# A change to a kernel

A Trainium2 kernel in Tile. Each change is traced through the code before it is run; then its result is given, and at the end why.

## The inputs

From the reference program:

~~~python
kernel_name = 'mk_conv_preact_d2_conv_nchw256_0e73cd'
~~~

The reference program's inputs, by name, type and shape:

~~~text
x: float32 [2, 256, 128, 128]
L0_conv_off_w1: float32 [18, 256, 3, 3]
L0_conv_def_w1: float32 [256, 1, 3, 3]
L0_conv_bw1: float32 [256]
L0_conv_bb1: float32 [256]
L0_conv_off_w2: float32 [18, 256, 3, 3]
L0_conv_def_w2: float32 [256, 1, 3, 3]
L0_conv_bw2: float32 [256]
L0_conv_bb2: float32 [256]
L0_conv_off_w3: float32 [18, 256, 3, 3]
L0_conv_def_w3: float32 [256, 1, 3, 3]
L0_conv_bw3: float32 [256]
L0_conv_bb3: float32 [256]
L0_conv_conv_w: float32 [256, 256, 1, 1]
L0_conv_conv_b: float32 [256]
L0_conv_n1_w: float32 [256]
L0_conv_n1_b: float32 [256]
L0_conv_n2_w: float32 [256]
L0_conv_n2_b: float32 [256]
L0_conv_mlp_w1: float32 [512, 256]
L0_conv_mlp_b1: float32 [512]
L0_conv_mlp_w2: float32 [256, 512]
L0_conv_mlp_b2: float32 [256]
L1_conv_weight: float32 [256, 256, 3, 3]
L1_conv_bias: float32 [256]
L1_conv_Wp: float32 [1]
L1_conv_Wn: float32 [1]
~~~

## The kernel

This version passes the check below. Parts that the changes do not touch are left out, as marked.

~~~python
from contextlib import ExitStack
import concourse.bass as bass
import concourse.tile as tile
from concourse import mybir
from concourse._compat import with_exitstack
from concourse.masks import make_identity
F32 = mybir.dt.float32
I32 = mybir.dt.int32
U32 = mybir.dt.uint32
AF = mybir.ActivationFunctionType
ALU = mybir.AluOpType
AX = mybir.AxisListType
PSUM = bass.MemoryType.PSUM
DRAM = bass.MemoryType.DRAM
P = 128
W = 128
C = 256
KC = C // P
HID = 512
MC = HID // P
R = 4
NG = R * W
DILS = (1, 9, 12)
NTAP = 27
NOFF = 2 * NTAP
NZ = NTAP * 18
ZG = 8
ZRING = 40
LN_EPS = 1e-6
GN_EPS = 1e-5
REACH = 3
LIMIT = float(REACH)
RI, CI = 2, 10
TR, TC = RI + 2 * REACH, CI + 2 * REACH
NT = -(-(W + 2 * REACH) // CI)
WT = NT * CI + 2 * REACH
AO = 9
# ... lines 38 to 44 stand in the diff
THR_HI = 3277.0 / 2.0**16
THR_LO = THR - THR_HI
THR_HALF_ULP = 2.0**-29
@with_exitstack
def conv_preact_kernel(ctx: ExitStack, tc: tile.TileContext, t: dict, out: bass.AP):
    nc = tc.nc
    x = t["x"]
    NB, _, H, _ = x.shape
    HW = H * W
    NGRP = H // R
    NR = (H + 2 * REACH) // RI
    HT = NR * RI + 2 * REACH
    const = ctx.enter_context(tc.tile_pool(name="const", bufs=1))
# ... lines 58 to 61 left out
    mhalf = const.tile([P, NG // 32], F32, name="mhalf")
    nc.vector.memset(mhalf, -0.5)
    mean_w = const.tile([P, P], F32, name="mean_w")
    nc.vector.memset(mean_w, 1.0 / C)
    def load(name, shape, src):
        tl = const.tile(shape, F32, name=name)
        nc.sync.dma_start(tl, src)
        return tl
    gmask = load("gmask", [P, P], t["gmask"])
    convw = load("convw", [P, KC, C], t["convw"].rearrange("(k p) o -> p k o", p=P))
    w1 = load("w1", [P, KC, HID], t["w1"].rearrange("(k p) o -> p k o", p=P))
    w2 = load("w2", [P, MC, C], t["w2"].rearrange("(k p) o -> p k o", p=P))
    defw = load("defw", [P, KC, NTAP], t["defw"].rearrange("(k p) t -> p k t", p=P))
    bw = load("bw", [P, 3, KC], t["bw"])
    bb = load("bb", [P, 3, KC], t["bb"])
    b1 = load("b1", [P, MC], t["b1"])
    b2 = load("b2", [P, KC], t["b2"])
    convb = load("convb", [P, KC], t["convb"])
    n1w = load("n1w", [P, KC], t["n1w"])
    n1b = load("n1b", [P, KC], t["n1b"])
    n2w = load("n2w", [P, KC], t["n2w"])
    n2b = load("n2b", [P, KC], t["n2b"])
    l1b = load("l1b", [P, KC], t["l1b"])
    def dram(name, shape):
        return [scratch.tile(shape, F32, name=f"{name}{b}", tag=f"{name}{b}") for b in range(NB)]
    table = dram("table", [HT * WT, C])
    NPAIR = H // RI + 1
    hats = dram("hats", [NOFF // 6, NPAIR, NH, RI * W])
    offd = dram("offd", [H, W, NOFF])
    g12d = dram("g12d", [C, HW])
    x1d = dram("x1d", [C, HW])
    yd = scratch.tile([3, C, HW], F32, name="yd")
    stats2 = [
        const.tile([P, KC, NGRP, 6], F32, name=f"stats2_{b}", tag=f"stats2_{b}") for b in range(NB)
    ]
    def group_norm(stats, name, psum):
# ... lines 98 to 100 left out
        mean = const.tile([P, KC], F32, name=f"{name}_mean", tag=f"{name}_mean")
        rstd = const.tile([P, KC], F32, name=f"{name}_rstd", tag=f"{name}_rstd")
        pm = psum()
        nc.tensor.matmul(pm[:, 0:KC], lhsT=gmask, rhs=mv[:, :, 0], start=True, stop=True)
        nc.vector.tensor_copy(mean, pm[:, 0:KC])
        d = small.tile([P, KC], F32, name="gnd", tag="gnd")
        nc.vector.tensor_tensor(d, mv[:, :, 0], mean, ALU.subtract)
        nc.vector.tensor_tensor(d, d, d, ALU.mult)
        nc.vector.tensor_tensor(d, d, mv[:, :, 1], ALU.add)
        pv = psum()
        nc.tensor.matmul(pv[:, 0:KC], lhsT=gmask, rhs=d, start=True, stop=True)
        var = small.tile([P, KC], F32, name="gnvar", tag="gnvar")
        nc.vector.tensor_scalar(var, pv[:, 0:KC], GN_EPS, None, ALU.add)
# ... lines 114 to 120 stand in the diff
    amax = const.tile([P, NB * (H // ZG)], F32, name="amax")
    def phase_a(b, pool, psum, k):
        mean, rstd = gn1[b]
        tv = table[b].rearrange("(y x) c -> y x c", x=WT)
        zero = k["zero"]
        for y0, y1 in ((0, 2 * REACH), (2 * REACH + H, HT)):
            for yy in range(y0, y1):
                for x0 in range(0, WT, P):
                    n = min(P, WT - x0)
                    nc.sync.dma_start(tv[yy, x0 : x0 + n, :], zero[0:n])
        for x0, x1 in ((0, 2 * REACH), (2 * REACH + W, WT)):
            for xx in range(x0, x1):
                nc.sync.dma_start(tv[2 * REACH : 2 * REACH + H, xx, :], zero[0:H])
        zr = k["zr"]
        def columns(g):
            xt = pool.tile([P, KC, R, W], F32, name="xa", tag="xa", bufs=3)
            nc.sync.dma_start(
                xt, x[b].rearrange("(k p) h w -> p k h w", p=P)[:, :, g * R : (g + 1) * R, :]
            )
            for c in range(KC):
                normalise(xt[:, c], xt[:, c], mean[:, c : c + 1], rstd[:, c : c + 1])
            ts = pool.tile([P, R, C], F32, name="ts", tag="ts", bufs=2)
            for h in range(R // 2):
                tp = psum.tile([P, 512], F32, name="tpa", tag="tp", bufs=2)
                for j in range(2):
                    for c in range(KC):
                        nc.tensor.transpose(
                            tp[:, (j * KC + c) * P : (j * KC + c + 1) * P],
                            xt[:, c, 2 * h + j, :],
                            ident,
                        )
                nc.scalar.copy(ts[:, 2 * h : 2 * h + 2, :].rearrange("p r c -> p (r c)"), tp)
            nc.sync.dma_start(
                tv[2 * REACH + g * R : 2 * REACH + (g + 1) * R, 2 * REACH : 2 * REACH + W, :]
# ... lines 155 to 157 left out
            for r in range(R):
                pz = psum.tile([P, 512], F32, name="pz", tag="pz", bufs=2)
                for c in range(KC):
                    nc.tensor.matmul(
                        pz[:, 0:NZ],
                        lhsT=xt[:, c, r, :],
# ... lines 164 to 167 left out
                (nc.scalar.copy if r % 2 else nc.vector.tensor_copy)(
                    zr[:, (g * R + r) % ZRING, :], pz[:, 0:NZ]
                )
        def offsets(G):
            po = psum.tile([P, 512], F32, name="po", tag="po", bufs=1)
            pov = po[:, 0 : ZG * NOFF].rearrange("p (r n) -> p r n", n=NOFF)
            todo = []
            for br, dil in enumerate(DILS):
                for tap in (4, 0, 1, 2, 3, 5, 6, 7, 8):
                    ky, kx = tap // 3 - 1, tap % 3 - 1
                    y = max(G * ZG, -ky * dil)
                    y1 = min((G + 1) * ZG, H - ky * dil)
                    while y < y1:
                        s = (y + ky * dil) % ZRING
                        n = min(y1 - y, ZRING - s)
                        todo.append((br, tap, k["dxs"].index(kx * dil), y - G * ZG, s, n))
                        y += n
            for i, (br, tap, dx, r0, s, n) in enumerate(todo):
                z0 = (br * 9 + tap) * 18
                nc.tensor.matmul(
                    pov[:, r0 : r0 + n, br * 18 : br * 18 + 18],
# ... lines 189 to 191 left out
                    stop=i == len(todo) - 1,
# ... lines 193 to 207 left out
        def make_hats(g, offs, r0):
            pp = psum.tile([P, 512], F32, name="pp", tag="pp", bufs=1)
            for r in range(R):
                nc.tensor.transpose(pp[0:NOFF, r * W : (r + 1) * W], offs[:, r0 + r, :], ident)
            pl = k["planes"][g % 2]
            nc.vector.tensor_copy(pl[0:NOFF, :], pp[0:NOFF, :])
            for q in range(NOFF // 6):
                ph = psum.tile([P, 512], F32, name="ph", tag="ph", bufs=2)
                nc.tensor.matmul(
                    ph[0:NH],
                    lhsT=k["hatw"][0:NPLANE, q * NH : (q + 1) * NH],
# ... lines 219 to 222 left out
                hb = pool.tile([P, NG], F32, name="hb", tag="hb", bufs=4)
                nc.scalar.activation(hb[0:NH], ph[0:NH], AF.Abs)
                nc.vector.tensor_scalar(hb[0:NH], hb[0:NH], 1.0, 1.0, ALU.min, ALU.subtract)
                odd = pair_parity(q)
                r = 0
                while r < R:
                    j, i = divmod(g * R + r + odd, RI)
                    n = RI - i if i else (R - r) // RI * RI or R - r
                    if n < RI:
                        nc.sync.dma_start(
                            hats[b][q, j, :, i * W : (i + n) * W],
                            hb[0:NH, r * W : (r + n) * W],
                        )
                    else:
                        nc.sync.dma_start(
                            hats[b][q, j : j + n // RI].rearrange("j h n -> h j n"),
                            hb[0:NH, r * W : (r + n) * W].rearrange(
                                "h (j n) -> h j n", n=RI * W
# ... lines 241 to 244 left out
        for g in range(NGRP):
            columns(g)
            while G < H // ZG and min(H - 1, G * ZG + ZG - 1 + max(DILS)) < (g + 1) * R:
                offs = offsets(G)
                for j in range(ZG // R):
                    make_hats(G * (ZG // R) + j, offs, j * R)
                G += 1
    with ExitStack() as actx:
        psum = actx.enter_context(tc.tile_pool(name="ps_a", bufs=1, space=PSUM))
        def gps():
            return psum.tile([P, 512], F32, name="gnps", tag="tp", bufs=2)
        ap = actx.enter_context(tc.tile_pool(name="apool", bufs=1))
        dxs = sorted({d * s for d in DILS for s in (-1, 0, 1)})
        k = {
            "dxs": dxs,
            "zero": ap.tile([P, C], F32, name="zero"),
            "wz": ap.tile([P, KC, NZ], F32, name="wz"),
            "shift": ap.tile([P, len(dxs), P], F32, name="shift"),
            "hatw": ap.tile([P, NOFF // 6 * NH], F32, name="hatw"),
            "zr": ap.tile([P, ZRING, NZ], F32, name="zr"),
            "planes": [ap.tile([P, NG], F32, name=f"planes{i}") for i in range(2)],
# ... lines 266 to 272 left out
        XT = min(4, NGRP)
        for b in range(NB):
            stats = ap.tile([P, KC, NGRP, 6], F32, name=f"stats1_{b}", tag=f"stats1_{b}")
            for c in range(KC):
                for g0 in range(0, NGRP, XT):
                    xt = ap.tile([P, XT * NG], F32, name="xt", tag="xt", bufs=3)
                    nc.sync.dma_start(
                        xt,
                        x[b, c * P : (c + 1) * P].rearrange("p h w -> p (h w)")[
                            :, g0 * NG : (g0 + XT) * NG
                        ],
                    )
                    for j in range(XT):
                        nc.vector.bn_stats(stats[:, c, g0 + j, :], xt[:, j * NG : (j + 1) * NG])
            gn1.append(group_norm(stats, f"gn1_{b}", gps))
        for b in range(NB):
            phase_a(b, ap, psum, k)
    far = small.tile([P, 1], F32, name="far", tag="far")
    nc.vector.tensor_reduce(far, amax, AX.X, ALU.max)
    farall = small.tile([P, 1], F32, name="farall", tag="farall")
    nc.gpsimd.partition_all_reduce(farall, far, P, bass.bass_isa.ReduceOp.max)
# ... lines 294 to 464 stand in the diff
                    (hy, 0, [[0, TC], [3 * HP, TR]]),
                    (hx, 3 * TR * HP, [[3 * HP, TC], [0, TR]]),
                ):
# ... lines 468 to 505 stand in the diff
                tap = (ky + 1) * 3 + kx + 1
                x0, x1 = max(0, -REACH - kx * dil), min(W, W + REACH - kx * dil)
                u0 = x0 + kx * dil + REACH
                w = defw[:, c, br * 9 + tap : br * 9 + tap + 1]
# ... lines 510 to 580 stand in the diff
        dw = pool.tile([P, NTAP, C], F32, name="dw", tag="dw", bufs=1)
        nc.sync.dma_start(dw, t["defwt"].partition_broadcast(P))
        with tc.For_i(0, H, 1) as y:
            of = pool.tile([P, NOFF], F32, name="of", tag="of", bufs=1)
            nc.sync.dma_start(of, offd[b][bass.ds(y, 1)].rearrange("a w n -> w (a n)"))
            yb = pool.tile([P, NTAP], F32, name="yb", tag="yb", bufs=1)
            nc.sync.dma_start(
                yb, t["ybase"][bass.ds(y, 1)].rearrange("a n -> (a n)").partition_broadcast(P)
            )
            def tmp(name, n=2 * NTAP, dt=F32):
                return pool.tile([P, n], dt, name=name, tag=name, bufs=1)
            pos, ints, fl, gt, om = tmp("pos"), tmp("ints", dt=I32), tmp("fl"), tmp("gt"), tmp("om")
            ov = of.rearrange("p (b c k) -> p c b k", b=3, c=2)
            for c, src in ((0, yb), (1, xbase)):
                nc.vector.tensor_tensor(
                    pos[:, c * NTAP : (c + 1) * NTAP].rearrange("p (b k) -> p b k", k=9),
                    ov[:, c],
                    src.rearrange("p (b k) -> p b k", k=9),
                    ALU.add,
                )
            for c, hi in ((0, H), (1, W)):
# ... lines 602 to 606 left out
            nc.vector.tensor_tensor(fl, fl, gt, ALU.subtract)
            nc.vector.tensor_tensor(pos, pos, fl, ALU.subtract)
            nc.vector.tensor_scalar(om, pos, -1.0, 1.0, ALU.mult, ALU.add)
            wt, at = tmp("wt", 4 * NTAP), tmp("at", 4 * NTAP, U32)
            xi = gt[:, 0:NTAP]
            for dy, wy in ((0, om), (1, pos)):
                for dx, wx in ((0, om), (1, pos)):
                    s = slice((2 * dy + dx) * NTAP, (2 * dy + dx + 1) * NTAP)
                    nc.vector.tensor_tensor(
                        wt[:, s], wy[:, 0:NTAP], wx[:, NTAP : 2 * NTAP], ALU.mult
                    )
                    nc.vector.tensor_scalar(
                        xi, fl[:, NTAP : 2 * NTAP],
                        float((2 * REACH + dy) * WT + 2 * REACH + dx), None, ALU.add,
                    )
                    nc.vector.scalar_tensor_tensor(
                        at[:, s], fl[:, 0:NTAP], float(WT), xi, ALU.mult, ALU.add
                    )
            acc = pool.tile([P, 3, C], F32, name="acc", tag="acc", bufs=1)
            nc.vector.memset(acc, 0.0)
            for tap in range(NTAP):
                s = pool.tile([P, C], F32, name="s", tag="s", bufs=2)
                for j in range(4):
                    G = pool.tile([P, C], F32, name="G", tag="G", bufs=8)
                    i = j * NTAP + tap
                    nc.gpsimd.indirect_dma_start(
                        out=G,
                        out_offset=None,
                        in_=table[b],
                        in_offset=bass.IndirectOffsetOnAxis(ap=at[:, i : i + 1], axis=0),
                    )
                    w = wt[:, i : i + 1]
                    if j == 0:
                        nc.vector.tensor_scalar(s, G, w, None, ALU.mult)
                    else:
                        nc.vector.scalar_tensor_tensor(s, G, w, s, ALU.mult, ALU.add)
                nc.vector.tensor_tensor(s, s, dw[:, tap, :], ALU.mult)
                nc.vector.tensor_tensor(acc[:, tap // 9, :], acc[:, tap // 9, :], s, ALU.add)
# ... lines 645 to 664 stand in the diff
            pool = bctx.enter_context(tc.tile_pool(name="gpool", bufs=1))
            for b in range(NB):
                sample_any(b, pool, psum)
    with cmp.Else():
        with ExitStack() as bctx:
            psum = bctx.enter_context(tc.tile_pool(name="ps_b", bufs=1, space=PSUM))
            pool = bctx.enter_context(tc.tile_pool(name="bpool", bufs=1))
# ... lines 672 to 690 stand in the diff
        scale = []
        for name in ("wp", "wn"):
            s = pool.tile([P, 1], F32, name=name, tag=name, bufs=1)
            nc.sync.dma_start(s, t[name].partition_broadcast(P))
            scale.append(s)
        wp, wn = scale
        nc.vector.tensor_scalar(wn, wn, -1.0, None, ALU.mult)
        def col(name):
            return pool.tile([P, 1], F32, name=name, tag=name, bufs=1)
        own, m, mh, ml, pr, er, z, nc_ = (
            col(f"q_{i}") for i in ("own", "m", "mh", "ml", "pr", "er", "z", "nc")
        )
# ... lines 703 to 705 left out
        nc.gpsimd.partition_all_reduce(m, own, P, bass.bass_isa.ReduceOp.max)
        def ts(dst, a, s1, op0, s2=None, op1=None):
            nc.vector.tensor_scalar(dst, a, s1, s2, op0, *(() if op1 is None else (op1,)))
        ts(mh, m, 4097.0, ALU.mult)
        nc.vector.tensor_tensor(ml, mh, m, ALU.subtract)
        nc.vector.tensor_tensor(mh, mh, ml, ALU.subtract)
        nc.vector.tensor_tensor(ml, m, mh, ALU.subtract)
        ts(pr, m, THR, ALU.mult)
        nc.vector.scalar_tensor_tensor(er, mh, THR_HI, pr, ALU.mult, ALU.subtract)
        nc.vector.scalar_tensor_tensor(er, mh, THR_LO, er, ALU.mult, ALU.add)
        nc.vector.scalar_tensor_tensor(er, ml, THR_HI, er, ALU.mult, ALU.add)
        nc.vector.scalar_tensor_tensor(er, ml, THR_LO, er, ALU.mult, ALU.add)
        nc.vector.scalar_tensor_tensor(er, m, THR_HALF_ULP, er, ALU.mult, ALU.add)
        ts(z, m, 0.0, ALU.is_equal)
        nc.vector.tensor_tensor(pr, pr, z, ALU.add)
        ts(nc_, er, -1.0, ALU.mult)
        for k in range(KC):
            for tap in range(9):
                w = wq[:, k, tap, :]
                up = pool.tile([P, C], F32, name="up", tag="up", bufs=1)
                ts(up, w, pr, ALU.subtract, er, ALU.is_ge)
                dn = pool.tile([P, C], F32, name="dn", tag="dn", bufs=1)
                ts(dn, w, pr, ALU.add, nc_, ALU.is_le)
                ts(up, up, wp, ALU.mult)
                nc.vector.scalar_tensor_tensor(w, dn, wn, up, ALU.mult, ALU.add)
        return wq
    def phase_c(b, pool, psum, cring, wq):
        mean, rstd = group_norm(
            stats2[b], f"gn2_{b}", lambda: psum.tile([P, 512], F32, name="gnps", tag="gn", bufs=2)
        )
        xv = x1d[b].rearrange("(k p) (h w) -> p k h w", p=P, w=W)
        ov = out[b].rearrange("(k p) h w -> p k h w", p=P)
        for g in range(NGRP):
            lo, hi = max(0, g * R - 1), min(H, g * R + R + 1)
            xl = pool.tile([P, KC, R + 2, W], F32, name="xl", tag="xl", bufs=3)
            r0, n = lo - (g * R - 1), hi - lo
            for k in range(KC):
                nc.sync.dma_start(xl[:, k, r0 : r0 + n, :], xv[:, k, lo:hi, :])
            xc = cring[g % len(cring)]
            for k in range(KC):
                normalise(
                    xc[:, k, r0 : r0 + n, 1 : 1 + W],
                    xl[:, k, r0 : r0 + n, :],
                    mean[:, k : k + 1],
                    rstd[:, k : k + 1],
# ... lines 751 to 753 left out
            if g == NGRP - 1:
                nc.vector.memset(xc[:, :, R + 1, :], 0.0)
            for m in range(KC):
                pc = psum.tile([P, 512], F32, name="pc", tag="pc", bufs=4)
                i = 0
                for k in range(KC):
                    for ky in range(3):
                        for kx in range(3):
                            nc.tensor.matmul(
                                pc,
                                lhsT=wq[:, k, ky * 3 + kx, m * P : (m + 1) * P],
                                rhs=xc[:, k, ky : ky + R, kx : kx + W],
# ... lines 766 to 769 left out
                o = pool.tile([P, NG], F32, name="o", tag="o", bufs=3)
                nc.vector.scalar_tensor_tensor(
                    o,
                    pc,
                    l1b[:, m : m + 1],
                    xl[:, m, 1 : 1 + R, :].rearrange("p r w -> p (r w)"),
                    ALU.add,
                    ALU.add,
                )
                nc.sync.dma_start(
                    ov[:, m, g * R : (g + 1) * R, :].rearrange("p r w -> p (r w)"), o
                )
    with ExitStack() as cctx:
        psum = cctx.enter_context(tc.tile_pool(name="ps_c", bufs=1, space=PSUM))
        cp = cctx.enter_context(tc.tile_pool(name="cpool", bufs=1))
        cring = [
            cp.tile([P, KC, R + 2, W + 2], F32, name=f"cring{i}", tag=f"cring{i}")
            for i in range(3)
        ]
        for xc in cring:
            nc.vector.memset(xc[:, :, :, 0:1], 0.0)
            nc.vector.memset(xc[:, :, :, W + 1 : W + 2], 0.0)
        wq = quantise(cp)
        for b in range(NB):
            phase_c(b, cp, psum, cring, wq)
def kernel(**inputs):
    import concourse.bacc as bacc
    import numpy as np
    from concourse.bass_utils import run_bass_kernel_spmd
    a = {k: np.asarray(v) for k, v in inputs.items()}
    x = a["x"]
    H = x.shape[2]
    l0 = {k[len("L0_conv_") :]: v for k, v in a.items() if k.startswith("L0_conv_")}
    def per_channel(v):
        return v.reshape(-1, P).T
# ... lines 805 to 817 left out
    for br, dil in enumerate(DILS):
# ... lines 819 to 869 left out
~~~

## The check

Each version is built for the chip and then run in the instruction-level simulator with its race detector on. The run must end, and the outputs must be finite and agree with the reference within bounds. A version can fail by a data race, a semaphore race, a deadlock, NaN or inf, wrong values, a read of memory that it has not written, or a refusal by the build. The simulator fills memory that was never written with NaN and refuses most reads of bytes that still belong to an earlier tile. Tile gives a tile its slot at its first write; tiles of one tag take their slots in the order in which the code first writes them, while other ready work may be reordered; a deadlock over slots is found when the kernel is built.

## Change 1, to the kernel above

~~~diff
--- before.py
+++ after.py
@@ -38,7 +38,8 @@
 WA = 2 * 12 + W
 NH = 3 * (TR + TC)
 RINGS = (12, 28, 32)
-PASSES = ((2,), (1, 0))
+BRS = (0, 1, 2)
+LAG = 5
 XCLS = (0, 1, 2, 8, 9)
 NPLANE = NOFF + RI + len(XCLS) + 1
 THR = 13421773.0 / 2.0**28
@@ -114,7 +115,7 @@
         nc.gpsimd.tensor_tensor(rstd, var, mhalf[:, 0:KC], ALU.pow)
         return mean, rstd
     def normalise(dst, src, mean, rstd):
-        nc.vector.tensor_scalar(dst, src, mean, rstd, ALU.subtract, ALU.mult)
+        return nc.vector.tensor_scalar(dst, src, mean, rstd, ALU.subtract, ALU.mult)
     def pair_parity(q):
         return (REACH + (q % 3 - 1) * DILS[q // 3]) % RI
     gn1 = []
@@ -294,171 +295,200 @@
     flag = const.tile([P, 1], I32, name="flag")
     nc.vector.tensor_scalar(flag, farall, LIMIT, None, ALU.is_gt)
     beyond = nc.values_load(flag[0:1, 0:1], min_val=0, max_val=1)
+    def free(ins):
+        return ins
     class Tail:
-        def __init__(self, b, pool, psum):
-            self.b, self.pool, self.psum = b, pool, psum
-            self.sums = {}
-        def normalised(self, v):
-            pool, psum = self.pool, self.psum
-            pm = psum.tile([P, 512], F32, name="lnm", tag="st", bufs=2)
+        def __init__(self, pool, psum, pin):
+            self.pool, self.psum, self.pin = pool, psum, pin
+            self.running = []
+            self.now = 0
+        def begin(self, chain, wait):
+            self.running.append([self.now + wait, chain])
+        def advance(self):
+            self.now += 1
+            for item in list(self.running):
+                if item[0] <= self.now:
+                    n = next(item[1], None)
+                    if n is None:
+                        self.running.remove(item)
+                    else:
+                        item[0] = self.now + n
+        def tile(self, name):
+            return self.pool.tile([P, KC, NG], F32, name=name, tag="v", bufs=8)
+        def bank(self, name):
+            return self.psum.tile([P, 512], F32, name=name, tag="tl", bufs=4)
+        def matmul(self, out, pairs):
+            n = len(pairs)
+            for i, (w, v) in enumerate(pairs):
+                self.pin(
+                    nc.tensor.matmul(out, lhsT=w, rhs=v, start=i == 0, stop=i == n - 1)
+                )
+        def normalised(self, dst, src):
+            pool, pin = self.pool, self.pin
+            pm = self.bank("lnm")
+            self.matmul(pm, [(mean_w, src[:, c, :]) for c in range(KC)])
             for c in range(KC):
-                nc.tensor.matmul(
-                    pm, lhsT=mean_w, rhs=v[:, c, :], start=c == 0, stop=c == KC - 1
-                )
-            for c in range(KC):
-                nc.vector.tensor_tensor(v[:, c, :], v[:, c, :], pm, ALU.subtract)
-            sq = pool.tile([P, KC, NG], F32, name="sq", tag="sq", bufs=2)
-            nc.scalar.activation(sq, v, AF.Square)
-            pv = psum.tile([P, 512], F32, name="lnv", tag="st", bufs=2)
-            for c in range(KC):
-                nc.tensor.matmul(
-                    pv, lhsT=mean_w, rhs=sq[:, c, :], start=c == 0, stop=c == KC - 1
-                )
+                pin(nc.vector.tensor_tensor(dst[:, c, :], src[:, c, :], pm, ALU.subtract))
+            yield 3
+            sq = self.tile("sq")
+            pin(nc.scalar.activation(sq, dst, AF.Square))
+            yield 1
+            pv = self.bank("lnv")
+            self.matmul(pv, [(mean_w, sq[:, c, :]) for c in range(KC)])
             rs = pool.tile([P, NG], F32, name="rs", tag="rs", bufs=2)
-            nc.vector.transpose(rs, pv)
+            pin(nc.vector.transpose(rs, pv))
             ve = pool.tile([P, NG // 32], F32, name="ve", tag="ve", bufs=2)
-            nc.vector.tensor_scalar(
-                ve, rs.rearrange("p (n i) -> p n i", i=32)[:, :, 0], LN_EPS, None, ALU.add
+            pin(
+                nc.vector.tensor_scalar(
+                    ve, rs.rearrange("p (n i) -> p n i", i=32)[:, :, 0], LN_EPS, None, ALU.add
+                )
             )
             nc.gpsimd.tensor_tensor(ve, ve, mhalf, ALU.pow)
-            nc.vector.transpose(rs, ve.unsqueeze(2).broadcast_to([P, NG // 32, 32]))
+            yield 2
+            pin(nc.vector.transpose(rs, ve.unsqueeze(2).broadcast_to([P, NG // 32, 32])))
             for c in range(KC):
-                nc.vector.tensor_tensor(v[:, c, :], v[:, c, :], rs, ALU.mult)
-        def branch(self, br, g, y):
-            b, pool = self.b, self.pool
+                pin(nc.vector.tensor_tensor(dst[:, c, :], dst[:, c, :], rs, ALU.mult))
+        def branch(self, b, br, g, y):
+            pin = self.pin
             cols = slice(g * NG, (g + 1) * NG)
-            self.normalised(y)
-            ge = pool.tile([P, KC, NG], F32, name="ge", tag="ge", bufs=2)
+            gv = g12d[b].rearrange("(k p) f -> p k f", p=P)[:, :, cols]
+            v = self.tile(f"v{br}")
+            yield from self.normalised(v, y)
+            if br != 0:
+                other = self.tile("other")
+                nc.sync.dma_start(other, gv)
+            if br == 2:
+                xn = self.tile("xn")
+                nc.sync.dma_start(
+                    xn, x[b].rearrange("(k p) h w -> p k (h w)", p=P)[:, :, cols]
+                )
+            yield 3
             for c in range(KC):
-                nc.scalar.activation(
-                    ge[:, c, :], y[:, c, :], AF.Gelu,
-                    scale=bw[:, br, c : c + 1], bias=bb[:, br, c : c + 1],
+                pin(
+                    nc.scalar.activation(
+                        v[:, c, :], v[:, c, :], AF.Gelu,
+                        scale=bw[:, br, c : c + 1], bias=bb[:, br, c : c + 1],
+                    )
                 )
             if br == 2:
-                nc.sync.dma_start(g12d[b].rearrange("(k p) f -> p k f", p=P)[:, :, cols], ge)
-            elif br == 0:
-                self.sums[g] = self.mix(g, ge)
-            else:
-                S = self.sums.pop(g)
-                g12 = pool.tile([P, KC, NG], F32, name="g12", tag="g12", bufs=2)
-                nc.sync.dma_start(g12, g12d[b].rearrange("(k p) f -> p k f", p=P)[:, :, cols])
-                nc.vector.tensor_tensor(S, S, ge, ALU.add)
-                nc.vector.tensor_tensor(S, S, g12, ALU.add)
-                self.finish(g, S)
-        def mix(self, g, ge):
-            pool, psum = self.pool, self.psum
-            mean, rstd = gn1[self.b]
-            xn = pool.tile([P, KC, NG], F32, name="xn", tag="xn", bufs=2)
+                mean, rstd = gn1[b]
+                for c in range(KC):
+                    pin(normalise(xn[:, c], xn[:, c], mean[:, c : c + 1], rstd[:, c : c + 1]))
+            yield 1
+            if br == 2:
+                yield 2
+                yield from self.finish(b, g, v, other, xn)
+                return
+            if br == 1:
+                pin(nc.vector.tensor_tensor(v, v, other, ALU.add))
+            nc.sync.dma_start(gv, v)
+        def finish(self, b, g, S, other, xn):
+            pin = self.pin
+            for m in range(KC):
+                pc = self.bank("pc1")
+                self.matmul(
+                    pc, [(convw[:, c, m * P : (m + 1) * P], xn[:, c, :]) for c in range(KC)]
+                )
+                pin(
+                    nc.vector.scalar_tensor_tensor(
+                        S[:, m, :], pc, convb[:, m : m + 1], S[:, m, :], ALU.add, ALU.add
+                    )
+                )
+            pin(nc.vector.tensor_tensor(S, S, other, ALU.add))
+            yield 4
+            yield from self.normalised(S, S)
+            yield 3
+            for c in range(KC):
+                pin(
+                    nc.scalar.activation(
+                        S[:, c, :], S[:, c, :], AF.Identity,
+                        scale=n1w[:, c : c + 1], bias=n1b[:, c : c + 1],
+                    )
+                )
+            yield 1
+            hT = []
+            for m in range(MC):
+                if m % KC == 0:
+                    hT.append(self.tile("hT"))
+                hp = self.bank("hp")
+                self.matmul(hp, [(w1[:, c, m * P : (m + 1) * P], S[:, c, :]) for c in range(KC)])
+                pin(
+                    nc.scalar.activation(
+                        hT[-1][:, m % KC, :], hp, AF.Gelu, bias=b1[:, m : m + 1]
+                    )
+                )
+                yield 1
+            for m in range(KC):
+                h2 = self.bank("h2")
+                self.matmul(
+                    h2,
+                    [
+                        (w2[:, c, m * P : (m + 1) * P], hT[c // KC][:, c % KC, :])
+                        for c in range(MC)
+                    ],
+                )
+                pin(
+                    nc.vector.scalar_tensor_tensor(
+                        S[:, m, :], h2, b2[:, m : m + 1], S[:, m, :], ALU.add, ALU.add
+                    )
+                )
+                yield 1
+            yield 3
+            xr = self.tile("xr")
             nc.sync.dma_start(
-                xn,
-                x[self.b].rearrange("(k p) h w -> p k (h w)", p=P)[:, :, g * NG : (g + 1) * NG],
+                xr, x[b].rearrange("(k p) h w -> p k (h w)", p=P)[:, :, g * NG : (g + 1) * NG]
             )
+            yield from self.normalised(S, S)
             for c in range(KC):
-                normalise(xn[:, c], xn[:, c], mean[:, c : c + 1], rstd[:, c : c + 1])
-            S = pool.tile([P, KC, NG], F32, name="S", tag="S", bufs=4)
-            for m in range(KC):
-                pc = psum.tile([P, 512], F32, name="pc1", tag="mm", bufs=2)
-                for c in range(KC):
-                    nc.tensor.matmul(
-                        pc,
-                        lhsT=convw[:, c, m * P : (m + 1) * P],
-                        rhs=xn[:, c, :],
-                        start=c == 0,
-                        stop=c == KC - 1,
-                    )
-                nc.vector.scalar_tensor_tensor(
-                    S[:, m, :], pc, convb[:, m : m + 1], ge[:, m, :], ALU.add, ALU.add
-                )
-            return S
-        def finish(self, g, S):
-            b, pool, psum = self.b, self.pool, self.psum
-            xr = pool.tile([P, KC, NG], F32, name="xr", tag="xr", bufs=1)
-            nc.sync.dma_start(
-                xr,
-                x[b].rearrange("(k p) h w -> p k (h w)", p=P)[:, :, g * NG : (g + 1) * NG],
-            )
-            self.normalised(S)
+                pin(
+                    nc.scalar.activation(
+                        xr[:, c, :], xr[:, c, :], AF.Identity, bias=n2b[:, c : c + 1]
+                    )
+                )
+            yield 2
             for c in range(KC):
-                nc.scalar.activation(
-                    S[:, c, :], S[:, c, :], AF.Identity,
-                    scale=n1w[:, c : c + 1], bias=n1b[:, c : c + 1],
-                )
-            hT = pool.tile([P, MC, NG], F32, name="hT", tag="hT", bufs=1)
-            for m in range(MC):
-                hp = psum.tile([P, 512], F32, name="hp", tag="mm", bufs=2)
-                for c in range(KC):
-                    nc.tensor.matmul(
-                        hp,
-                        lhsT=w1[:, c, m * P : (m + 1) * P],
-                        rhs=S[:, c, :],
-                        start=c == 0,
-                        stop=c == KC - 1,
-                    )
-                nc.scalar.activation(hT[:, m, :], hp, AF.Gelu, bias=b1[:, m : m + 1])
-            for m in range(KC):
-                h2 = psum.tile([P, 512], F32, name="h2", tag="mm", bufs=2)
-                for c in range(MC):
-                    nc.tensor.matmul(
-                        h2,
-                        lhsT=w2[:, c, m * P : (m + 1) * P],
-                        rhs=hT[:, c, :],
-                        start=c == 0,
-                        stop=c == MC - 1,
-                    )
-                nc.vector.scalar_tensor_tensor(
-                    S[:, m, :], h2, b2[:, m : m + 1], S[:, m, :], ALU.add, ALU.add
-                )
-            self.normalised(S)
-            for c in range(KC):
-                nc.scalar.activation(
-                    xr[:, c, :], xr[:, c, :], AF.Identity, bias=n2b[:, c : c + 1]
-                )
-                nc.vector.scalar_tensor_tensor(
-                    S[:, c, :], S[:, c, :], n2w[:, c : c + 1], xr[:, c, :], ALU.mult, ALU.add
-                )
-                nc.vector.bn_stats(stats2[b][:, c, g, :], S[:, c, :])
+                pin(
+                    nc.vector.scalar_tensor_tensor(
+                        S[:, c, :], S[:, c, :], n2w[:, c : c + 1], xr[:, c, :], ALU.mult, ALU.add
+                    )
+                )
+                pin(nc.vector.bn_stats(stats2[b][:, c, g, :], S[:, c, :]))
             nc.sync.dma_start(
                 x1d[b].rearrange("(k p) f -> p k f", p=P)[:, :, g * NG : (g + 1) * NG], S
             )
-    def sample_near(b, pool, psum, k):
-        tail = Tail(b, pool, psum)
-        th, hh = table[b].tensor, hats[b].tensor
-        t_off, h_off = table[b].offset, hats[b].offset
+    def sample_near(pool, psum, k):
+        pin = tc.keep_in_program_order
+        tail = Tail(pool, psum, pin)
         HP = RI * W
-        units = [(brs, Rt, br) for brs in PASSES for Rt in range(NR) for br in brs]
-        xts, built, begun = {}, {}, {br: set() for br in range(3)}
-        done = dict.fromkeys(range(3), 0)
-        def load_tiles(brs, Rt):
-            parts = []
-            for t0 in range(0, NT, NT // 2):
-                xt = pool.tile([P, NT // 2, C], F32, name="xs", tag="xs", bufs=3)
-                for T in range(NT // 2):
-                    src = bass.AP(
-                        th,
-                        t_off + (Rt * RI * WT + (t0 + T) * CI) * C,
-                        [[C, TC], [WT * C, TR], [1, C]],
-                    )
-                    nc.sync.dma_start(xt[:, T, :], src)
-                parts.append(xt)
-            xts[brs, Rt] = parts
+        units = [(b, Rt, br) for b in range(NB) for Rt in range(NR) for br in BRS]
+        xts, hbs, begun = {}, {}, set()
+        done = {(b, br): 0 for b in range(NB) for br in BRS}
+        def load_tiles(b, Rt):
+            xts[b, Rt] = []
+            for T in range(NT):
+                xt = pool.tile([P, C], F32, name="xs", tag="xs", bufs=20)
+                src = bass.AP(
+                    table[b].tensor,
+                    table[b].offset + (Rt * RI * WT + T * CI) * C,
+                    [[C, TC], [WT * C, TR], [1, C]],
+                )
+                nc.sync.dma_start(xt, src)
+                xts[b, Rt].append(xt)
         def valid(Rt, br, ky):
             s0 = Rt * RI - REACH - ky * DILS[br]
             i0, i1 = max(0, -s0), min(RI, H - s0)
             return (i0, i1) if i0 < i1 else None
-        def build(u):
-            brs, Rt, br = units[u]
-            dil = DILS[br]
-            A = k["A"][u % len(k["A"])]
-            for ky in (-1, 0, 1):
-                v = valid(Rt, br, ky)
-                if v is None:
-                    continue
-                i0, i1 = v
+        def taps(u):
+            return [ky for ky in (-1, 0, 1) if valid(units[u][1], units[u][2], ky)]
+        def load_hats(u):
+            b, Rt, br = units[u]
+            for ky in taps(u):
+                i0, i1 = valid(Rt, br, ky)
                 j, i = divmod(
-                    Rt * RI - REACH - ky * dil + i0 + pair_parity(br * 3 + ky + 1), RI
+                    Rt * RI - REACH - ky * DILS[br] + i0 + pair_parity(br * 3 + ky + 1), RI
                 )
                 assert i == i0
-                base = h_off + ((br * 3 + ky + 1) * NPAIR + j) * NH * HP
+                base = hats[b].offset + ((br * 3 + ky + 1) * NPAIR + j) * NH * HP
                 hy = pool.tile([P, 3, HP], F32, name="hy", tag="hy", bufs=3)
                 hx = pool.tile([P, 3, HP], F32, name="hx", tag="hx", bufs=3)
                 for h, start, dims in (
@@ -468,38 +498,42 @@
                     if i1 - i0 == RI:
                         nc.sync.dma_start(
                             h.rearrange("p t n -> p (t n)"),
-                            bass.AP(hh, base + start, dims + [[1, 3 * HP]]),
+                            bass.AP(hats[b].tensor, base + start, dims + [[1, 3 * HP]]),
                         )
                     else:
                         for tap in range(3):
                             nc.sync.dma_start(
                                 h[:, tap, i0 * W : i1 * W],
                                 bass.AP(
-                                    hh,
+                                    hats[b].tensor,
                                     base + start + tap * HP + i0 * W,
                                     dims + [[1, (i1 - i0) * W]],
                                 ),
                             )
-                Af = A.rearrange("p t i w -> p (t i w)")
-                part = list(Af.ap[0])
-                dst = bass.AP(
-                    Af.tensor,
-                    Af.offset + ((ky + 1) * 3 * RI + i0) * WA + AO + REACH - dil,
-                    [part, [RI * WA + dil, 3], [WA, i1 - i0], [1, W]],
-                )
+                hbs[u, ky] = hy, hx
+        def build(u, ky):
+            b, Rt, br = units[u]
+            dil = DILS[br]
+            i0, i1 = valid(Rt, br, ky)
+            hy, hx = hbs.pop((u, ky))
+            Af = k["A"][u % len(k["A"])].rearrange("p t i w -> p (t i w)")
+            dst = bass.AP(
+                Af.tensor,
+                Af.offset + ((ky + 1) * 3 * RI + i0) * WA + AO + REACH - dil,
+                [list(Af.ap[0]), [RI * WA + dil, 3], [WA, i1 - i0], [1, W]],
+            )
+            pin(
                 nc.vector.tensor_tensor(
                     dst,
                     hy[:, :, i0 * W : i1 * W].rearrange("p t (i w) -> p t i w", w=W),
                     hx[:, :, i0 * W : i1 * W].rearrange("p t (i w) -> p t i w", w=W),
                     ALU.mult,
                 )
-            built[u] = A
-        def accumulate(br, c, ev, Rt, ky):
+            )
+        def accumulate(u, c, ev, ky):
+            b, Rt, br = units[u]
             dil = DILS[br]
-            v = valid(Rt, br, ky)
-            if v is None:
-                return
-            i0, i1 = v
+            i0, i1 = valid(Rt, br, ky)
             ring = k["rings"][br]
             n_ring = RINGS[br]
             for kx in (0, -1, 1):
@@ -510,71 +544,89 @@
                 i = i0
                 while i < i1:
                     y = Rt * RI - REACH - ky * dil + i
-                    new = (c, y) not in begun[br]
+                    new = (b, br, c, y) not in begun
                     j = i + 1
                     while (
                         j < i1
                         and (y + j - i) % n_ring
-                        and ((c, y + j - i) not in begun[br]) == new
+                        and ((b, br, c, y + j - i) not in begun) == new
                     ):
                         j += 1
                     dst = ring[:, c, y % n_ring : y % n_ring + j - i, x0:x1]
                     src = ev[:, tap * RI + i : tap * RI + j, u0 : u0 + x1 - x0]
                     if new:
                         assert kx == 0
-                        nc.vector.tensor_scalar(dst, src, w, None, ALU.mult)
-                        begun[br] |= {(c, y + m) for m in range(j - i)}
+                        pin(nc.vector.tensor_scalar(dst, src, w, None, ALU.mult))
+                        begun.update((b, br, c, y + m) for m in range(j - i))
                     else:
-                        nc.vector.scalar_tensor_tensor(dst, src, w, dst, ALU.mult, ALU.add)
+                        pin(
+                            nc.vector.scalar_tensor_tensor(
+                                dst, src, w, dst, ALU.mult, ALU.add
+                            )
+                        )
                     i = j
-        load_tiles(*units[0][0:2])
-        build(0)
-        for u, (brs, Rt, br) in enumerate(units):
+        def sample(u, c):
+            b, Rt, br = units[u]
+            kys = taps(u)
+            tail.advance()
             if u + 1 < len(units):
-                if units[u + 1][0:2] not in xts:
-                    load_tiles(*units[u + 1][0:2])
-                build(u + 1)
-            A = built.pop(u).rearrange("p t i w -> p (t i) w")
-            kys = [ky for ky in (-1, 0, 1) if valid(Rt, br, ky)]
-            m0, m1 = ((kys[0] + 1) * 3 * RI, (kys[-1] + 2) * 3 * RI) if kys else (0, 0)
-            n = m1 - m0
-            for c in range(KC if kys else 0):
-                ev = pool.tile([P, 9 * RI, NT * CI], F32, name="ev", tag="ev", bufs=2)
-                for t0 in range(0, NT, 4):
-                    nt = min(4, NT - t0)
-                    pm = psum.tile([P, 4, 256], F32, name="pm", tag="pm", bufs=2)
-                    for j in range(nt):
-                        T = t0 + j
+                todo = taps(u + 1)
+                for ky in todo[:2] if c == 0 else todo[2:]:
+                    build(u + 1, ky)
+            if not kys:
+                tail.advance()
+                return
+            A = k["A"][u % len(k["A"])].rearrange("p t i w -> p (t i) w")
+            m0, m1 = (kys[0] + 1) * 3 * RI, (kys[-1] + 2) * 3 * RI
+            n = (m1 - m0) * CI
+            ev = pool.tile([P, 9 * RI, NT * CI], F32, name="ev", tag="ev", bufs=2)
+            for T in range(0, NT, 2):
+                if T // 2 == NT // 4:
+                    tail.advance()
+                pm = psum.tile([P, 2, 256], F32, name="pm", tag="pm", bufs=4)
+                for j in range(2):
+                    pin(
                         nc.tensor.matmul(
-                            pm[:, j, 0 : n * CI],
-                            lhsT=xts[brs, Rt][T // (NT // 2)][
-                                :, T % (NT // 2), c * P : (c + 1) * P
-                            ],
-                            rhs=A[:, m0:m1, AO + T * CI : AO + (T + 1) * CI],
+                            pm[:, j, 0:n],
+                            lhsT=xts[b, Rt][T + j][:, c * P : (c + 1) * P],
+                            rhs=A[:, m0:m1, AO + (T + j) * CI : AO + (T + j + 1) * CI],
                             start=True,
                             stop=True,
                         )
+                    )
+                pin(
                     nc.scalar.copy(
-                        ev[:, m0:m1, t0 * CI : (t0 + nt) * CI].rearrange(
+                        ev[:, m0:m1, T * CI : (T + 2) * CI].rearrange(
                             "p m (t j) -> p t m j", j=CI
                         ),
-                        pm[:, 0:nt, 0 : n * CI].rearrange("p t (m j) -> p t m j", j=CI),
-                    )
-                for ky in kys:
-                    accumulate(br, c, ev, Rt, ky)
-            if br == brs[-1]:
-                xts.pop((brs, Rt))
-            while done[br] < NGRP and (
+                        pm[:, :, 0:n].rearrange("p t (m j) -> p t m j", j=CI),
+                    )
+                )
+            for ky in kys:
+                accumulate(u, c, ev, ky)
+        load_tiles(*units[0][0:2])
+        load_hats(0)
+        for ky in taps(0):
+            build(0, ky)
+        load_hats(1)
+        for u, (b, Rt, br) in enumerate(units):
+            if br == BRS[0] and u + len(BRS) < len(units):
+                load_tiles(*units[u + len(BRS)][0:2])
+            for c in range(KC):
+                sample(u, c)
+                if c == 0 and u + 2 < len(units):
+                    load_hats(u + 2)
+            while done[b, br] < NGRP and (
                 Rt == NR - 1
-                or (done[br] + 1) * R - 1 < (Rt + 1) * RI - REACH - DILS[br]
+                or (done[b, br] + 1) * R - 1 < (Rt + 1) * RI - REACH - DILS[br]
             ):
-                g = done[br]
+                g = done[b, br]
                 r0 = g * R % RINGS[br]
-                tail.branch(
-                    br, g,
-                    k["rings"][br][:, :, r0 : r0 + R, :].rearrange("p k r w -> p k (r w)"),
-                )
-                done[br] += 1
+                ring = k["rings"][br][:, :, r0 : r0 + R, :].rearrange("p k r w -> p k (r w)")
+                tail.begin(tail.branch(b, br, g, ring), LAG)
+                done[b, br] += 1
+        while tail.running:
+            tail.advance()
     def sample_any(b, pool, psum):
         xbase = pool.tile([P, NTAP], F32, name="xbase", tag="xbase", bufs=1)
         nc.sync.dma_start(xbase, t["xbase"])
@@ -645,20 +697,21 @@
             for br in range(3):
                 yT = pool.tile([P, KC, P], F32, name="yT", tag="yT", bufs=2)
                 for c in range(KC):
-                    tp = psum.tile([P, 512], F32, name="tpg", tag="st", bufs=2)
+                    tp = psum.tile([P, 512], F32, name="tpg", tag="tl", bufs=4)
                     nc.tensor.transpose(tp[:, 0:P], acc[:, br, c * P : (c + 1) * P], ident)
                     nc.scalar.copy(yT[:, c, :], tp[:, 0:P])
                 nc.sync.dma_start(
                     yd[br].rearrange("(k p) f -> p k f", p=P)[:, :, bass.ds(y * W, W)], yT
                 )
-        tail = Tail(b, pool, psum)
+        tail = Tail(pool, psum, free)
         for g in range(NGRP):
-            for br in (2, 0, 1):
+            for br in BRS:
                 yt = pool.tile([P, KC, NG], F32, name="yt", tag="yt", bufs=2)
                 nc.sync.dma_start(
                     yt, yd[br].rearrange("(k p) f -> p k f", p=P)[:, :, g * NG : (g + 1) * NG]
                 )
-                tail.branch(br, g, yt)
+                for _ in tail.branch(b, br, g, yt):
+                    pass
     with tc.If(beyond > 0) as cmp:
         with ExitStack() as bctx:
             psum = bctx.enter_context(tc.tile_pool(name="ps_g", bufs=1, space=PSUM))
@@ -672,19 +725,12 @@
             k = {
                 "A": [pool.tile([P, 9, RI, WA], F32, name=f"A{i}") for i in range(2)],
             }
-            ring = pool.tile(
-                [P, KC, max(sum(RINGS[br] for br in brs) for brs in PASSES), W], F32, name="ring"
-            )
-            k["rings"] = {}
-            for brs in PASSES:
-                r0 = 0
-                for br in brs:
-                    k["rings"][br] = ring[:, :, r0 : r0 + RINGS[br], :]
-                    r0 += RINGS[br]
+            k["rings"] = [
+                pool.tile([P, KC, n, W], F32, name=f"ring{i}") for i, n in enumerate(RINGS)
+            ]
             for A in k["A"]:
                 nc.vector.memset(A, 0.0)
-            for b in range(NB):
-                sample_near(b, pool, psum, k)
+            sample_near(pool, psum, k)
     def quantise(pool):
         wq = pool.tile([P, KC, 9, C], F32, name="wq", tag="wq", bufs=1)
         nc.sync.dma_start(wq, t["l1w"].rearrange("(k p) t o -> p k t o", p=P))
~~~

### Trace

1. The diff, hunk by hunk.
- Constants: `PASSES` goes; `BRS = (0, 1, 2)` and `LAG = 5` come.
- `normalise` returns its instruction.
- `Tail` becomes a set of generators stepped by `advance()`. SBUF tiles share tag `v`, bufs=8; PSUM tiles share tag `tl`, bufs=4. Partial sums go through `g12d`.
- `sample_near` now runs over all b. `xs` is [P, C] with bufs=20, hats load two units ahead, and `pm` is [P, 2, 256] with bufs=4.
- `sample_any` takes `free`, tag `tl`, and drains each chain at once.
- There are three separate rings of 12, 28 and 32 rows, and one `sample_near` call.

2. PSUM. `pm` is 2·256·4 = 2048 B, one bank, times 4; `tl` is 2048 B, one bank, times 4. That makes 8 banks of 8. With all nine taps n = 18·10 = 180, which is at most 256, so each matmul stays in its bank. Each is start and stop alone in disjoint columns, so clearing the bits is harmless. Closed.

3. SBUF in the near path, per partition: A 21888, rings 73728, xs 20480, hy and hx 18432, ev 20160, v 32768, rs and ve about 4.3 KB. The sum is about 191.8 KB. Constants add roughly 15 KB, against about 208 KiB usable. It seems to fit, but the small pool and some constants are not printed, so the total cannot be formed exactly.

4. Ring reuse: can a delayed chain read rows already overwritten? NT = 14, so `T // 2 == NT // 4` holds once, at T=6. Each `sample` advances twice, a unit four times, an Rt twelve times. A chain begun after unit u first runs at advance 5, the opening of unit u+2 and ahead of its accumulates. The next unit of the same branch is u+3. The first step of `normalised(v, y)` does all the reads of y (`self.matmul(pm, ...)` and the subtract) before its `yield 3`. A live span is at most 2·dil+5 rows, giving 7, 23 and 29 against 12, 28 and 32. Units without taps also advance twice per c. The rings hold.

5. `g12d` order. From `(done + 1) * R - 1 < (Rt + 1) * RI - REACH - DILS[br]`, group g is released at Rt = 2g+3 for br 0, 2g+7 for br 1 and 2g+9 for br 2. Br 0 writes `gv` long before br 1 reads it, and br 1 writes at its local step 10, before br 2's read one Rt pair later. At the end of an image br 1 writes at its local 10, but br 2 of the same unit round starts only 4 advances later and loads `other` at its own local 6, which is br 1's local 10. Br 1 is earlier in `running`, so its write is issued first. Order holds.

6. `hy`/`hx` with bufs=3: `load_hats(u + 2)` comes while the third hat of u+1 is unbuilt, so four are wanted. The fourth load only waits for `build(u + 1, ky)` in c=1, which needs nothing from that load. Similarly 28 `xs` tiles are wanted of 20, and the surplus loads wait for the last units of the current Rt, which do not need them. No cycle appears.

7. Tag `v`: local times in one br 2 chain, from the yields.
- 0: v written. 3: sq. 4: sq last read. 6: `other`, `xn`. 9: Gelu. 12: finish, after which `other` and `xn` are dead.
- 19 and 20: sq. 26 and 28: the two hT, dead at 31. 35: xr. 38 and 39: sq. 43: S and xr dead.
- A br 0 or br 1 chain: v 0 to 10, sq 3 to 4, and for br 1 `other` 6 to 10.

8. Steady state. Each branch releases a group every second Rt, so period 24, all at odd Rt, with br 0 eight and br 1 four advances ahead of br 2. At br 2 local 4: v1, other1, v2, sq2, previous S, hT0, hT1 = 7. At local 6 br 1 is stepped first and frees two, leaving 6. Eight slots suffice in the middle of an image.

9. End of an image: does the flush change the count? With N = NGRP, NR = 2N+3, so the last Rt is 2N+2. Br 2 satisfies the inequality up to g = N-4, at Rt = 2N+1. At the last Rt, `Rt == NR - 1` makes the `while` begin g = N-3, N-2 and N-1 together. Br 1 reached N-3 at Rt = 2N+1, so it begins N-2 and N-1 together. This holds for every H that is a multiple of 4 and at least 12. Put H = 128: N = 32, br 2 flushes 29, 30, 31, and br 1 flushes 30, 31.

10. Set t = 0 where the three br 2 chains first run. Br 2 g28 (Rt 65) is then at local 12, g27 (Rt 63) at local 36, and the two br 1 chains at local 4.
- t = -1: S27, xr27, S28, other28, xn28, two br 1 v and two sq make 9. Is this already stuck? other28 and xn28 are released by g28's finish at t = 0. Between the two advances there is no sample matmul: the next image's unit Rt=0, br 0 has no taps, or the final drain is running. PE and DVE can reach it without that sq, if the pin orders each engine separately; the body of `keep_in_program_order` is not shown. So not yet certain.
- t = 0 afterwards: S27, xr27, S28, two br 1 v. The sq tiles are read by `pv`, then three new v are written: exactly 8.

11. t = 2. The list begins with g27, at local 38: `sq = self.tile("sq")`, written by `AF.Square`. This is the ninth tile. Who could release a slot?
- S27 and xr27 are last used at local 43, after this very sq.
- S28 needs its own sq at local 19 (t = 7), written later in the tag.
- The two br 1 v end at local 10, after `tensor_tensor(v, v, other, ALU.add)`, and `other` is a later tile of the same tag (local 6, t = 2).
- The three br 2 v need sq at t = 3.
Every holder waits for another `v` tile, all behind sq27 in first-write order. Reordering cannot help: the three new v writes precede sq27 in code order within the tag, and no holder can finish with none free. A closed wait over slots.

12. Could the steps shift so this misses? The three starts coincide because `begin` uses the same `self.now`. The drain `while tail.running` only advances, so NB = 1 meets it too. `sample_any` drains one chain at a time: at most v, other, xn, sq or S, hT, hT, so it is safe.

13. Weighing. Step 11 is certain on every schedule for any usual H; it is met in the build, before values matter. The space sum of step 3 is a lesser possibility. Forecast: the build would find a deadlock over the eight `v` slots at the end-of-image flush.

Verdict before the run: it deadlocks (chance of passing: 5 in 100).

### Result

The version deadlocked.

~~~text
DeadlockException: Deadlock detected!
Tile xs_44722 (needed by I-44723, InstDMACopy from kernel.py::475) is waiting for a slot of tag 'xs' (without tag= or offset=, a tile's tag is its name) of pool 'bpool' (bufs=20); all of that tag's slots are held by xs_44439, xs_44441, xs_44443, xs_44445, xs_44447, xs_44449, xs_44451, xs_44453, xs_44455, xs_44457, xs_44459, xs_44461, xs_44463, xs_44465, xs_44710, xs_44712, xs_44714, xs_44716, xs_44718, xs_44720.
Tile sq_44858 (needed by I-44859, InstActivation from kernel.py::334) is waiting for a slot of tag 'v' of pool 'bpool' (bufs=8); all of that tag's slots are held by v1_44738, v1_44744, v2_43891, v2_44510, v2_44795, v2_44801, v2_44807, xr_44759.
Tile hy_44992 (needed by I-44994, InstDMACopy from kernel.py::505) is waiting for a slot of tag 'hy' (without tag= or offset=, a tile's tag is its name) of pool 'bpool' (bufs=3); all of that tag's slots are held by hy_44846, hy_44850, hy_44988.
Tile hx_44993 (needed by I-44997, InstDMACopy from kernel.py::505) is waiting for a slot of tag 'hx' (without tag= or offset=, a tile's tag is its name) of pool 'bpool' (bufs=3); all of that tag's slots are held by hx_44847, hx_44851, hx_44989.
If the tiles on a line above must be live at the same time, raise bufs= for their tag or give some of them another tag.
  line 912, in kernel: with tile.TileContext(nc) as tc:
~~~

## Trying a fix

Step 11 already found this fault. The message's `sq_44858`, needed at line 334, is its ninth tile; the eight holders of tag `v` are its five `v2`, two `v1` and `xr_44759`. A repair can keep flushed chains apart: more slots would need scarce SBUF, and long waits risk ring overwrites.

~~~diff
--- before.py
+++ after.py
@@ -624,4 +624,6 @@
                 r0 = g * R % RINGS[br]
                 ring = k["rings"][br][:, :, r0 : r0 + R, :].rearrange("p k r w -> p k (r w)")
+                while Rt == NR - 1 and tail.running:
+                    tail.advance()
                 tail.begin(tail.branch(b, br, g, ring), LAG)
                 done[b, br] += 1
~~~

At the last Rt every running chain is finished before another begins, so a flushed chain needs at most three `v` tiles. Earlier chains only run out, within the seven counted in mid-image. No ring is written during the drain, and br 1 stores `g12d` before br 2 reads it. Space is unchanged. A fault in the pinned order or the SBUF total could still have been hidden, a moderate risk. Chance of passing: 80 in 100.

The patched version passed the check.

The run confirms that the burst alone stopped the build: the printed space sum and the pinned order hid no further fault for this check; the patched version was not run on a chip. The patch cures the deadlock but adds more order than needed. At the last Rt it finishes every running chain, the older ones included, before each new start, so the flushed chains no longer overlap each other or the older ones. Only an image's last chain can still run beside sampling, that of the next image. Mid-image interleaving stays.

## Why change 1 failed

The rule follows from the slot order that Tile keeps: when every slot of a tag is held, at least one holder must be able to end without a later tile of that tag. Before the change each `branch` call was issued whole, and `sq`, `ge`, `S`, `xn` and `xr` had tags of their own. Only `S` was carried from the call for br 0 to the later one for br 1, in a tag of four slots, and finishing it needed no later `S`.

On a chip. The build stops while the instructions are being ordered, so no program exists and nothing reaches a chip.

The trace in hindsight. Step 11 decided it, and steps 7 and 9 hold under it: with NR = 2N+3, br 2 flushes three groups and br 1 two.

Step 10 left open whether nine wanted tiles at t = -1 already stick, resting on the unprinted `keep_in_program_order`; the three later v2 tiles among the holders show that the build got past it. Step 6's xs and hat shortages appear in the message only as waits beside the `v` cycle, and the patched version passes with those counts unchanged. It also leaves step 3's allocations as they were, so the space does suffice for this check.

To carry over. When sequential work becomes interleaved chains sharing one tag, count live tiles at the burst where several chains start together, such as an end-of-image flush, and check that some holder can finish without another tile of that tag.
